# A change to a kernel

A Trainium2 kernel in raw Bass. Each change is traced through the code before it is run; then its result is given, and at the end why.

## The inputs

From the reference program:

~~~python
kernel_name = 'mk_gnn_resnorm_d2_gnn_r32_e9f945'
~~~

The reference program's inputs, by name, type and shape:

~~~text
x: float32 [3125, 128]
src: int32 [100000]
dst: int32 [100000]
edge_attr_16: float32 [100000, 16]
edge_weight: float32 [100000]
node_vec1: float32 [3125, 1]
L0_gnn_w_enc: float32 [128, 128]
L0_gnn_b_enc: float32 [128]
L0_gnn_g_enc: float32 [128]
L0_gnn_be_enc: float32 [128]
L0_gnn_w_time: float32 [32, 1]
L0_gnn_b_time: float32 [32]
L0_gnn_g_time: float32 [32]
L0_gnn_be_time: float32 [32]
L0_gnn_wm: float32 [2, 160, 320]
L0_gnn_bm: float32 [2, 160]
L0_gnn_gm: float32 [2, 160]
L0_gnn_bem: float32 [2, 160]
L0_gnn_wu: float32 [2, 160, 320]
L0_gnn_bu: float32 [2, 160]
L0_gnn_gu: float32 [2, 160]
L0_gnn_beu: float32 [2, 160]
L0_gnn_wg: float32 [2, 1, 160]
L0_gnn_bg: float32 [2, 1]
L0_gnn_w_out: float32 [128, 160]
L0_gnn_b_out: float32 [128]
L1_gnn_Wl: float32 [3, 128, 128]
L1_gnn_bl: float32 [3, 128]
L1_gnn_Wr: float32 [3, 128, 128]
L1_gnn_br: float32 [3, 128]
L1_gnn_We: float32 [3, 16, 128]
L1_gnn_att_w: float32 [3, 4, 32]
L1_gnn_bias: float32 [3, 128]
L1_gnn_gamma: float32 [3, 128]
L1_gnn_beta: float32 [3, 128]
L1_gnn_Wf: float32 [128, 128]
L1_gnn_bf: float32 [128]
~~~

## The kernel

This version passes the check below. Parts that the changes do not touch are left out, as marked.

~~~python
from contextlib import ExitStack
import concourse.bass as bass
from concourse import mybir
F32 = mybir.dt.float32
BF16 = mybir.dt.bfloat16
I32 = mybir.dt.int32
ALU = mybir.AluOpType
ACT = mybir.ActivationFunctionType
AX = mybir.AxisListType
N = 3125
E = 100000
B = 96
NB = 33
NP = B * NB
LASTB = N - (NB - 1) * B
C = 782
LASTC = E - 127 * C
T = 912
NQ = T // 4
ROWS = 128 * T
RW = 19
D = 160
BIG = -float(2 ** 100)
LN_EPS = 1e-5
INPUTS = [
# ... lines 26 to 29 left out
class Queues:
    def __init__(self, new_sem):
        self.new_sem = new_sem
        self.names = ["sync", "gpsimd", "scalar", "tensor", "vector"]
        self.sem = {n: new_sem("s_" + n) for n in self.names}
        self.count = dict.fromkeys(self.names, 0)
        self.todo = {n: [] for n in self.names}
        self.dcount = {}
    def op(self, eng, fn, *waits):
        self.count[eng] += 1
        self.todo[eng].append((fn, waits, self.sem[eng], 1))
        return (self.sem[eng], self.count[eng])
    def dma(self, eng, sem, fn, *waits):
        key = sem.name
        self.dcount[key] = self.dcount.get(key, 0) + 16
        self.todo[eng].append((fn, waits, sem, 16))
        return (sem, self.dcount[key])
    def replay(self, name, eng):
        seen = {}
        for fn, waits, sem, inc in self.todo[name]:
            for w in waits:
                if w is None:
                    continue
                s, v = w
                if seen.get(s.name, 0) < v:
                    eng.wait_ge(s, v)
                    seen[s.name] = v
            fn(eng).then_inc(sem, inc)
def gnn_program(nc, a, out):
    with ExitStack() as ctx:
        def sb(name, shape, dt=F32):
            return ctx.enter_context(nc.sbuf_tensor(name, shape, dt))
        def sem(name):
            return ctx.enter_context(nc.semaphore(name))
        q = Queues(sem)
        V = lambda fn, *w: q.op("vector", fn, *w)
        S = lambda fn, *w: q.op("scalar", fn, *w)
        P = lambda fn, *w: q.op("tensor", fn, *w)
        G = lambda fn, *w: q.op("gpsimd", fn, *w)
        rec_d = nc.dram_tensor("rec_d", (ROWS + 128, RW), F32).ap()
        ste_d = nc.dram_tensor("ste_d", (T // 8, 112, 1024), F32).ap()
        tabs_d = [nc.dram_tensor("ptab_d", (NP, D), F32).ap(), nc.dram_tensor("gtab_d", (NP, 132), F32).ap()]
        SRC = sb("SRC", [128, T], I32)
        DL = sb("DL", [128, T])
        W = sb("W", [128, T])
        PM = sb("PM", [128, T])
        BT = sb("BT", [1, NQ], I32)
        ident = sb("ident", [128, 128])
        identb = sb("identb", [128, 128], BF16)
        iota = sb("iota", [128, B])
        iotab = sb("iotab", [128, B], BF16)
        ones = sb("ones", [128, 128])
        rmask = sb("rmask", [B, 1])
        eps = sb("eps", [128, 1])
        AR = sb("AR", [128, 48840])
        PS = [ctx.enter_context(nc.psum_tensor(f"PS{i}", [128, 512], F32)) for i in range(8)]
        cur = [0]
        def carve(n, parts=128):
            r = AR[0:parts, cur[0]:cur[0] + n]
            cur[0] += n
            assert cur[0] <= 48840, cur[0]
            return r
        X = carve(NB * 128, B).rearrange("p (b f) -> p b f", f=128)
        H = carve(NB * D, B).rearrange("p (b f) -> p b f", f=D)
        Zf = carve(NB * 161, B)
        Z = Zf.rearrange("p (b f) -> p b f", f=161)
# ... lines 96 to 99 left out
        XJ = carve(32 * D)
        STE = carve(4 * 1024, 112).rearrange("p (g n) -> p g n", g=4)
        SQB = carve(4 * 384).rearrange("p (g k n) -> p g k n", g=4, k=4)
# ... lines 103 to 107 left out
        EB = carve(2 * 640).rearrange("p (g n) -> p g n", g=2)
        LB = carve(2 * 644).rearrange("p (g k n) -> p g k n", g=2, k=4)
        VB = carve(3 * 648).rearrange("p (g k n) -> p g k n", g=3, k=4)
        JK = carve(D)
        cur[0] = u0
        RL = carve(2 * 512).rearrange("p (g n) -> p g n", g=2)
        AB = carve(2 * 512).rearrange("p (g n) -> p g n", g=2)
        PX = carve(3 * 528).rearrange("p (g k h c) -> p g k h c", g=3, k=4, h=4)
        MB = carve(2 * 1024, B).bitcast(BF16).rearrange("p (g k h n) -> p g k h n", g=2, k=4, h=4)
        TR = carve(960, B).bitcast(BF16)
        NBB = carve(5 * 192).bitcast(BF16).rearrange("p (g k n) -> p g k n", g=5, k=4)
        AL = carve(6 * 16).rearrange("p (g n) -> p g n", g=6)
        HI = carve(3 * 8).bitcast(BF16).rearrange("p (g n) -> p g n", g=3)
        ARG = carve(3 * 16).rearrange("p (g n) -> p g n", g=3)
        SSQ = carve(4 * 8).rearrange("p (g n) -> p g n", g=4)
        MN = carve(5 * 4, B).rearrange("p (g n) -> p g n", g=5)
        DM = carve(5 * 4, B).rearrange("p (g n) -> p g n", g=5)
        R1 = carve(6 * 4, B).rearrange("p (g n) -> p g n", g=6)
        MT = carve(5 * 4, B).rearrange("p (g n) -> p g n", g=5)
        MALL = carve(34 * 4, B)
# ... lines 128 to 134 left out
        BPQ = carve(2 * D, 1)
        WU1 = carve(2 * 161)
        WU2 = carve(2 * 161, 32)
        BU = carve(161, 1)
        attB = gB[:, 0:128]
        att2B = nbeB[:, 0:128]
        WLx = WPQ1[:, 0:132]
        WEx = WPQ1[:, D:D + 132]
        nv = [carve(64, B) for _ in range(6)]
        end_carve = cur[0]
        one_row = ones[0:1, 0:B]
        c0 = G(lambda e: e.memset(ident[:, :], 0.0))
        c1 = G(lambda e: e.memset(ones[:, :], 1.0))
        c2 = G(lambda e: e.affine_select(out=ident[:, :], in_=ident[:, :], compare_op=ALU.not_equal, fill=1.0,
                                         base=0, pattern=[[-1, 128]], channel_multiplier=1), c0)
        c3 = G(lambda e: e.iota(iota[:, :], [[1, B]], base=0, channel_multiplier=0, allow_small_or_imprecise_dtypes=True))
        t_identb = V(lambda e: e.tensor_copy(identb[:, :], ident[:, :]), c2)
        t_iob = V(lambda e: e.tensor_copy(iotab[:, :], iota[:, :]), c3)
        t_eps = V(lambda e: e.memset(eps[:, :], LN_EPS))
        k = [0]
        def tmp(n, parts=128):
            r = AR[0:parts, k[0]:k[0] + n]
            k[0] += n
            assert k[0] <= 48840
            return r
        EA = tmp(C * 16)
        REC = tmp(C * RW)
# ... lines 162 to 174 left out
        PADT = tmp(57 * RW)
        LT = tmp(128)
        CG = tmp(34)
        CN = tmp(NB)
        NTi = tmp(NB).bitcast(I32)
        NT = tmp(NB)
        TE = tmp(NB)
        OFF = tmp(NB)
        BS = tmp(NB)
        tio = tmp(NQ, 1)
        tb = tmp(NQ, 1)
        RECv = REC.rearrange("p (c w) -> p c w", w=RW)
        s_ld = [sem(f"s_ld{i}") for i in range(4)]
# ... lines 188 to 210 left out
        g6 = G(lambda e: e.affine_select(out=LT, in_=LT, compare_op=ALU.is_gt, fill=0.0, base=0,
                                         pattern=[[1, 128]], channel_multiplier=-1), g6)
        g7 = G(lambda e: e.iota(tio, [[1, NQ]], base=0, channel_multiplier=0, allow_small_or_imprecise_dtypes=True))
        g8 = G(lambda e: e.memset(onesC, 1.0))
        g9 = G(lambda e: e.memset(rmask[:, :], 1.0))
# ... lines 216 to 220 left out
        for b in range(NB + 1):
            v = V(lambda e, b=b: e.tensor_scalar(ga, dstf, float(B * b), 0.0, ALU.is_ge, ALU.add,
                                                 accum_out=CG[:, b:b + 1]), v, v0)
        v = V(lambda e: e.tensor_tensor(CN, CG[:, 0:NB], CG[:, 1:NB + 1], ALU.subtract), v)
        P(lambda e: e.matmul(PS[0][:, 0:NB], LT, CN, start=True, stop=True), v, g6)
        p = P(lambda e: e.matmul(PS[1][:, 0:NB], ones[:, :], CN, start=True, stop=True), c1)
# ... lines 227 to 276 left out
        XO = AR[:, ring0:ring0 + 3 * 448].rearrange("p (g k w) -> p g k w", g=3, k=4)
        SG = STE
# ... lines 279 to 305 left out
        def load(dst, src, *waits):
            loading.append(q.dma("sync", s_w[wi[0]], lambda e: e.dma_start(dst, src), *waits))
        def loaded():
            t = loading[-1]
            loading.clear()
            wi[0] += 1
            return t
        node_sem_next = wi
        def row(v1):
            return v1.unsqueeze(0)
        def bc(v1, n):
            return v1.unsqueeze(0).to_broadcast([n, v1.shape[0]])
        def blocks(dst, src2d, width, *waits):
            load(dst[:, 0:NB - 1, :], src2d[0:(NB - 1) * B, :].rearrange("(b p) f -> p b f", p=B), *waits)
            load(dst[0:LASTB, NB - 1, :], src2d[(NB - 1) * B:N, :], *waits)
        def transpose_block(b, st, src, t_src_, ring1, ring2, two, bank, free):
            r = b % 3
            w = free.get(b - 3)
            p = P(lambda e: e.transpose(PS[bank][:, 0:B], src[:, b, 0:128], ident[0:B, 0:B]), t_src_, st.get("tf%d" % bank), c2)
            if two:
                p = P(lambda e: e.transpose(PS[bank][0:32, 128:128 + B], src[:, b, 128:D], ident[0:B, 0:B]))
            s = S(lambda e: e.activation(ring1[:, r, :], PS[bank][:, 0:B], ACT.Copy), p, w)
            if two:
                s = S(lambda e: e.activation(ring2[:, r, :], PS[bank][0:32, 128:128 + B], ACT.Copy))
            st["tf%d" % bank] = s
            return s
        def sumsq_norm(z3, width, sq, st, ssq, scale, *waits):
            v = V(lambda e: e.tensor_tensor(sq, z3, z3, ALU.mult), *waits)
            v = V(lambda e: e.tensor_reduce(ssq, sq, AX.X, ALU.add), v)
            s = S(lambda e: e.activation(ssq, ssq, ACT.Sqrt, bias=eps[0:B, :], scale=scale), v, t_eps)
            return V(lambda e: e.reciprocal(ssq, ssq), s)
        def mean_free(w3, d, width, *waits):
            v = V(lambda e: e.tensor_reduce(d, w3, AX.X, ALU.add), *waits)
            v = V(lambda e: e.tensor_scalar(d, d, 1.0 / width, None, ALU.mult), v)
            return V(lambda e: e.tensor_tensor(w3, w3, d.unsqueeze(2).to_broadcast(list(w3.shape)), ALU.subtract), v)
# ... lines 341 to 344 left out
        SQ = tab_flat[0:B, 0:NB * D].rearrange("p (b f) -> p b f", f=D)
        SQ128 = tab_flat[0:B, 0:NB * 128].rearrange("p (b f) -> p b f", f=128)
        TABQ = tab_flat.rearrange("p (b f) -> p b f", f=D)
# ... lines 348 to 355 left out
        WE = WU1[:, 0:128]
        BE = BU[:, 0:128]
        WT = WU2[0:2, 0:32]
# ... lines 359 to 366 left out
        ld = loaded()
# ... lines 368 to 392 left out
        XJ2 = XJ[:, 0:32 * 132].rearrange("p (g f) -> p g f", f=132)
        vw_ones = V(lambda e: e.memset(AR[:, z0:z0 + 1], 0.0), v_h)
        ENG = {"vector": mybir.EngineType.DVE, "tensor": mybir.EngineType.PE}
        def block_of(cache, name, j):
            g8 = j // 4
            if cache.get("g") != g8 and cache.get("h") != g8:
                cache["h"], cache["vh"] = cache.get("g"), cache.get("v")
                _, vs = nc.values_load_multi_w_load_instructions(
                    BT[0:1, g8 * 4:g8 * 4 + 4], engines=[ENG[name]], min_val=0, max_val=NB,
                    skip_runtime_bounds_check_because="a sum of NB comparisons, so 0 to NB")
                cache["g"], cache["v"] = g8, vs
            return (cache["v"] if cache["g"] == g8 else cache["vh"])[j % 4]
        edge_end = None
        for l in range(2):
# ... lines 407 to 457 left out
            cp, cv = {}, {}
            def need_ste(t, last_use, used):
                g8 = t // 8
                if g8 not in used:
                    used[g8] = q.dma("sync", s_ste[g8 % 4], lambda e: e.dma_start(STE[:, g8 % 4, :], ste_d[g8]),
                                     last_use.get(g8 - 4), *(ste_w[-4:] if g8 == 0 else []), td)
                return used[g8]
# ... lines 465 to 508 left out
                    def add(e, i=i):
                        o = ACC1[:, bass.ds(block_of(cv, "vector", i), 1), :]
                        return e.tensor_tensor(o, o, PS[4 + i % 3][0:B, 0:162].unsqueeze(1), ALU.add)
# ... lines 512 to 519 left out
            M = Z[:, :, 0:D]
# ... lines 521 to 527 left out
            U = acc_flat[:, 0:NB * 161].rearrange("p (b f) -> p b f", f=161)
# ... lines 529 to 556 left out
        BO = BPQ[:, 0:128]
# ... lines 558 to 560 left out
        ld = loaded()
        st = {}
        fr = {}
        fv = {}
        Z128 = Zf[:, 0:NB * 128].rearrange("p (b f) -> p b f", f=128)
        for b in range(NB):
            s = transpose_block(b, st, H, v_h, HT1, HT2, True, b % 2, fr)
            bk = 2 + b % 2
            o = PS[bk][0:B, 0:128]
            P(lambda e, b=b, o=o: e.matmul(o, HT1[:, b % 3, :], WO1, start=True, stop=False), s, ld, fv.get(b - 2))
            P(lambda e, b=b, o=o: e.matmul(o, HT2[:, b % 3, :], WO2, start=False, stop=False))
            fr[b] = P(lambda e, b=b, o=o: e.matmul(o, one_row, BO, start=False, stop=True))
            fv[b] = V(lambda e, b=b, o=o: e.tensor_copy(Z128[:, b, :], o), fr[b], v_h)
        bc33 = lambda v2: v2.unsqueeze(2).to_broadcast([B, NB, 128])
        bcF = lambda v2: v2.unsqueeze(1).to_broadcast([B, NB, 128])
        v = V(lambda e: e.tensor_tensor(SQ128, Z128, Z128, ALU.mult), fv[NB - 1])
        v = V(lambda e: e.tensor_reduce(n33, SQ128, AX.X, ALU.add), v)
        s = S(lambda e: e.activation(n33, n33, ACT.Sqrt), v)
        v = V(lambda e: e.tensor_scalar(n33, n33, 1e-12, None, ALU.max), s)
        v = V(lambda e: e.reciprocal(n33, n33), v)
        v = V(lambda e: e.tensor_tensor(Z128, Z128, bc33(n33), ALU.mult), v)
        def residual_norm(v):
            v = V(lambda e: e.tensor_tensor(X, X, Z128, ALU.add), v)
            v = V(lambda e: e.tensor_reduce(n33, X, AX.X, ALU.add), v)
            v = V(lambda e: e.tensor_scalar(n33, n33, 1.0 / 128, None, ALU.mult), v)
            v = V(lambda e: e.tensor_tensor(X, X, bc33(n33), ALU.subtract), v)
            r = sumsq_norm(X, 128, SQ128, {}, ssq33, 1.0 / 128, v)
            return V(lambda e: e.tensor_tensor(X, X, bc33(ssq33), ALU.mult), r)
        v_x = residual_norm(v)
        H2 = AR[0:B, NB * 128:NB * 128 + NB * 128].rearrange("p (b f) -> p b f", f=128)
        TABG = tab_flat[0:112, 0:34 * 132].rearrange("p (b f) -> p b f", f=132)
        Z132 = Zf[:, 0:NB * 132].rearrange("p (b f) -> p b f", f=132)
        ACC2 = acc_flat[:, 0:34 * 132].rearrange("p (b h c) -> p b h c", b=34, h=4)
        MALLv = MALL.rearrange("p (b h) -> p b h", h=4)
        WL = WPQ1[:, 0:128]
        BL = BPQ[:, 0:132]
        BR = BU[:, 0:132]
# ... lines 598 to 601 left out
        for l in range(3):
# ... lines 603 to 608 left out
            load(betB, bc(a["beta"][l], B))
            load(biB, bc(a["bias"][l], B))
            load(WEx[B:112, 0:128], a["We"][l], v_h, edge_end)
            ld = loaded()
            v = V(lambda e: e.tensor_scalar(att2B, attB, 0.2, None, ALU.mult), ld)
            v_a = V(lambda e: e.tensor_scalar(attB, attB, 0.8, None, ALU.mult), v)
            for w, lo, hi in ((WLx, 0, 128), (WRx, 0, 128), (BL, 0, 1), (BR, 0, 1), (WEx, B, 112)):
                w = w if lo else w[lo:hi, :]
                w = w[lo:hi, :] if lo else w
                v = V(lambda e, w=w, lo=lo, hi=hi: e.tensor_tensor(RL[lo:hi, 0, 0:128], w[:, 0:128], att2B[lo:hi, :], ALU.mult), v)
                v = V(lambda e, w=w, lo=lo, hi=hi: e.tensor_reduce(w[:, 128:132], RL[lo:hi, 0, 0:128].rearrange("p (h c) -> p h c", h=4), AX.X, ALU.add), v)
            v_t = V(lambda e: e.tensor_copy(TABG[B:112, :, :], WEx[B:112, :].unsqueeze(1).to_broadcast([16, 34, 132])), v, edge_end)
            ld = v_t
            V(lambda e: e.memset(TABG[0:B, NB, :], 0.0), v_h)
            V(lambda e: e.memset(acc_flat, 0.0))
            v_i = V(lambda e: e.memset(MALL, BIG))
            st = {}
            fr = {}
            fa = {}
            fv = {}
            for b in range(NB):
                s = transpose_block(b, st, hsrc, v_h, HT1, HT2, False, b % 2, fr)
                bk = 2 + b % 2
                bk2 = 4 + b % 2
                P(lambda e, b=b, bk=bk: e.matmul(PS[bk][0:B, 0:132], HT1[:, b % 3, :], WLx, start=True, stop=False), s, ld, fa.get(b - 2), v_h)
                P(lambda e, b=b, bk=bk: e.matmul(PS[bk][0:B, 0:132], one_row, BL, start=False, stop=True))
                P(lambda e, b=b, bk=bk2: e.matmul(PS[bk][0:B, 0:132], HT1[:, b % 3, :], WRx, start=True, stop=False), fv.get(b - 2))
                fr[b] = P(lambda e, b=b, bk=bk2: e.matmul(PS[bk][0:B, 0:132], one_row, BR, start=False, stop=True))
                fa[b] = S(lambda e, b=b, bk=bk: e.activation(Z132[:, b, :], PS[bk][0:B, 0:132], ACT.Copy), fr[b], v_h)
                fv[b] = V(lambda e, b=b, bk=bk2: e.tensor_copy(TABG[0:B, b, :], PS[bk][0:B, 0:132]), fr[b], edge_end)
            td = q.dma("sync", s_tab, lambda e: e.dma_start(tabs_d[1].rearrange("(b p) f -> p b f", p=B), Z132), fa[NB - 1], edge_end)
            gat, at, rt, alt, mut, lint, nbt, hit, mxp, mbt, trt, mnt, r1t, gp, argt, pt, pxt, sct, scs, act_ = ({} for _ in range(20))
            ste_t, ste_last, cp, cv, cs = {}, {}, {}, {}, {}
            bound = {}
            for j in range(NQ + 5):
                if j < NQ:
                    for t in range(4 * j, 4 * j + 4):
                        need_ste(min(t + 8, T - 1), ste_last, ste_t) if t else need_ste(0, ste_last, ste_t)
                        gat[t] = q.dma("gpsimd", s_g[t % 32], lambda e, t=t: e.indirect_dma_start(
                            out=XJ2[:, t % 32, :], out_offset=None, in_=tabs_d[1][:, :],
                            in_offset=bass.IndirectOffsetOnAxis(ap=SRC[:, t:t + 1], axis=0)),
                            td, pxt.get(j - 8))
                    for t in range(4 * j, 4 * j + 4):
                        o = PS[(t // 2) % 3][:, (t % 2) * 132:(t % 2 + 1) * 132]
                        P(lambda e, t=t, o=o, j=j: e.matmul(
                            o, STE[:, (t // 8) % 4, (t % 8) * 128:(t % 8 + 1) * 128],
                            TABG[:, bass.ds(block_of(cp, "tensor", j), 1), :], start=True, stop=False, skip_group_check=True),
                            need_ste(t, ste_last, ste_t), lint.get(t // 2 - 3), rt.get(t // 2 - 3), fv[NB - 1], ld)
                        at[t // 2] = P(lambda e, t=t, o=o: e.matmul(o, ident[:, :], XJ2[:, t % 32, :], start=False, stop=True, skip_group_check=True), gat[t])
                        if t % 2:
                            u = t // 2
                            rt[u] = S(lambda e, u=u, j=j: e.activation(
                                RL[:, j % 2, (u % 2) * 256:(u % 2) * 256 + 256].rearrange("p (k f) -> p k f", k=2),
                                PS[u % 3][:, 0:264].rearrange("p (k f) -> p k f", k=2)[:, :, 0:128], ACT.Relu), at[u], mut.get(j - 2), v_t)
                if 3 <= j <= NQ + 2:
                    i = j - 3
                    argt[i] = V(lambda e, i=i: e.tensor_tensor(ARG[:, i % 3, :], AL[:, i % 6, :], PS[5][:, 0:16], ALU.subtract), gp[i], pt.get(i - 3))
                    pt[i] = S(lambda e, i=i: e.activation(PX[:, i % 3, :, :, 32], ARG[:, i % 3, :].rearrange("p (k h) -> p k h", k=4), ACT.Exp), argt[i], scs.get(i - 3))
                if 2 <= j <= NQ + 1:
                    i = j - 2
                    m_ = MB[:, i % 2, :, :, :]
                    t1 = TR[:, 0:1024].rearrange("p (k h n) -> p k h n", k=2, h=4)
                    t2 = TR[:, 1024:1536].rearrange("p (h n) -> p h n", h=4)
                    t3 = TR[:, 1536:1792].rearrange("p (h n) -> p h n", h=4)
                    t4 = TR[:, 1792:1920].rearrange("p (h n) -> p h n", h=4)
                    v = trt[i] = V(lambda e, m_=m_: e.tensor_tensor(t1, m_[:, 0:2, :, :], m_[:, 2:4, :, :], ALU.max), mbt[i], mnt.get(i - 1))
                    v = V(lambda e: e.tensor_tensor(t2, t1[:, 0, :, :], t1[:, 1, :, :], ALU.max), v)
                    v = V(lambda e: e.tensor_tensor(t3, t2[:, :, 0:64], t2[:, :, 64:128], ALU.max), v)
                    v = V(lambda e: e.tensor_tensor(t4, t3[:, :, 0:32], t3[:, :, 32:64], ALU.max), v)
                    v = V(lambda e, i=i: e.tensor_reduce(MT[:, i % 5, :], t4, AX.X, ALU.max), v)
                    def mrow(e, i=i):
                        return MALLv[:, bass.ds(block_of(cv, "vector", i), 1), :]
                    mn = MN[:, i % 5, :].unsqueeze(1)
                    v = V(lambda e, i=i, mn=mn, mrow=mrow: e.tensor_tensor(mn, mrow(e), MT[:, i % 5, :].unsqueeze(1), ALU.max), v, v_i, gp.get(i - 5))
                    v = V(lambda e, i=i, mn=mn, mrow=mrow: e.tensor_tensor(DM[:, i % 5, :].unsqueeze(1), mrow(e), mn, ALU.subtract), v, r1t.get(i - 5))
                    mnt[i] = V(lambda e, mn=mn, mrow=mrow: e.tensor_copy(mrow(e), mn), v)
                    r1t[i] = S(lambda e, i=i: e.activation(R1[:, i % 6, :], DM[:, i % 5, :], ACT.Exp), mnt[i], act_.get(i - 6))
                    for kk in range(4):
                        t = 4 * i + kk
                        p = gp[i] = P(lambda e, i=i, kk=kk, t=t: e.matmul(
                            PS[5][:, kk * 4:kk * 4 + 4], STE[0:B, (t // 8) % 4, (t % 8) * 128:(t % 8 + 1) * 128],
                            MN[:, i % 5, :], start=True, stop=True, skip_group_check=True), mnt[i], argt.get(i - 1))
                        ste_last[t // 8] = p
                if 5 <= j:
                    i = j - 5
                    def scale(e, i=i):
                        o = ACC2[:, bass.ds(block_of(cs, "vector", i), 1), :, :]
                        return e.tensor_tensor(o, o, R1[:, i % 6, :].unsqueeze(1).unsqueeze(3).to_broadcast([B, 1, 4, 33]), ALU.mult)
                    def add(e, i=i):
                        o = ACC2[:, bass.ds(block_of(cs, "vector", i), 1), :, :]
                        return e.tensor_tensor(o, o, PS[6 + i % 2][0:B, 0:132].rearrange("p (a h c) -> p a h c", a=1, h=4), ALU.add)
                    v = V(scale, r1t[i], act_.get(i - 1))
                    act_[i] = V(add, v, scs[i])
                if 4 <= j <= NQ + 3:
                    i = j - 4
                    for kk in range(4):
                        scs[i] = P(lambda e, i=i, kk=kk: e.matmul(
                            PS[6 + i % 2][0:B, 0:132], SQB[:, i % 4, kk, :], PX[:, i % 3, kk, :, :].rearrange("p h c -> p (h c)"),
                            start=(kk == 0), stop=(kk == 3)), pxt[i], sct[i], act_.get(i - 2))
                if 1 <= j <= NQ:
                    i = j - 1
                    for kk in range(4):
                        t = 4 * i + kk
                        bk = 3 + t % 2
                        P(lambda e, i=i, kk=kk, bk=bk: e.matmul(
                            PS[bk][0:B, :].rearrange("p (h n) -> p h n", h=4), NBB[:, i % 5, kk, :],
                            identb[:, :].unsqueeze(1).to_broadcast([128, 4, 128]), start=True, stop=False, skip_group_check=True),
                            nbt[i], bound.get(t - 2), t_identb)
                        for h in range(4):
                            mxp[t] = P(lambda e, i=i, kk=kk, h=h, bk=bk: e.matmul(
                                PS[bk][0:B, h * 128:(h + 1) * 128], HI[:, i % 3, kk * 4 + h:kk * 4 + h + 1].to_broadcast([128, B]),
                                identb[:, :], start=False, stop=(h == 3), skip_group_check=True), hit[i])
                        mbt[i] = bound[t] = S(lambda e, i=i, kk=kk, bk=bk: e.activation(
                            MB[:, i % 2, kk, :, :].rearrange("p h n -> p (h n)"), PS[bk][0:B, :], ACT.Copy), mxp[t], trt.get(i - 2))
                if j < NQ:
                    for kk in range(4):
                        nbt[j] = V(lambda e, j=j, kk=kk: e.tensor_scalar(
                            NBB[:, j % 5, kk, :], iotab[:, :], DL[:, 4 * j + kk:4 * j + kk + 1], BIG, ALU.not_equal, ALU.mult),
                            mxp.get(4 * (j - 5) + 3), sct.get(j - 5), t_iob)
                    mut[j] = V(lambda e, j=j: e.tensor_tensor(
                        AB[:, j % 2, :].rearrange("p (k f) -> p k f", k=4), RL[:, j % 2, :].rearrange("p (k f) -> p k f", k=4),
                        attB.unsqueeze(1).to_broadcast([128, 4, 128]), ALU.mult), rt[2 * j], rt[2 * j + 1], v_a)
                    v = V(lambda e, j=j: e.tensor_reduce(AL[:, j % 6, :], AB[:, j % 2, :].rearrange("p (k f) -> p k f", f=32), AX.X, ALU.add), mut[j])
                    for u in (2 * j, 2 * j + 1):
                        al = AL[:, j % 6, (u % 2) * 8:(u % 2) * 8 + 8].rearrange("p (k h) -> p k h", k=2)
                        v1 = lint[u] = V(lambda e, u=u, al=al: e.tensor_tensor(
                            al, al, PS[u % 3][:, 0:264].rearrange("p (k f) -> p k f", k=2)[:, :, 128:132], ALU.add), v)
                    al = AL[:, j % 6, :].rearrange("p (k h) -> p k h", k=4)
                    alt[j] = V(lambda e, j=j, al=al: e.tensor_tensor(
                        al, al, PM[:, 4 * j:4 * j + 4].unsqueeze(2).to_broadcast([128, 4, 4]), ALU.add), v1)
                    hit[j] = V(lambda e, j=j: e.tensor_copy(HI[:, j % 3, :], AL[:, j % 6, :]), alt[j])
                if 3 <= j <= NQ + 2:
                    i = j - 3
                    sct[i] = S(lambda e, i=i: e.activation(
                        SQB[:, i % 4, :, :].rearrange("p k n -> p (k n)"), NBB[:, i % 5, :, :].rearrange("p k n -> p (k n)"),
                        ACT.Identity, bias=ones[:, 0:1], scale=-1.0 / BIG), nbt[i], scs.get(i - 4))
                    x0_ = (4 * i) % 32
                    pxt[i] = V(lambda e, i=i, x0_=x0_: e.tensor_tensor(
                        PX[:, i % 3, :, :, 0:32], XJ2[:, x0_:x0_ + 4, 0:128].rearrange("p k (h c) -> p k h c", h=4),
                        PX[:, i % 3, :, :, 32:33].to_broadcast([128, 4, 4, 32]), ALU.mult), pt[i])
            edge_end = act_[NQ - 1]
            O = H2
            A2 = ACC2[:, 0:NB, :, :]
            den = Zf[:, NB * 128:NB * 132].rearrange("p (b h) -> p b h", h=4)
            v = V(lambda e: e.tensor_scalar(den, A2[:, :, :, 32], 1e-16, None, ALU.add), edge_end, td)
            v = V(lambda e: e.reciprocal(den, den), v)
            Ov = O.rearrange("p b (h c) -> p b h c", h=4)
            for h in range(4):
                vv = V(lambda e, h=h: e.tensor_tensor(Ov[:, :, h, :], A2[:, :, h, 0:32], den[:, :, h:h + 1].to_broadcast([B, NB, 32]), ALU.mult), v, v_h)
            v = V(lambda e: e.tensor_tensor(O, O, bcF(biB), ALU.add), vv)
            v = V(lambda e: e.tensor_scalar(O[:, NB - 1, :], O[:, NB - 1, :], rmask[:, :], None, ALU.mult), v, g9)
            sm = RL[0:B, 0, 0:128]
            v = V(lambda e: e.tensor_reduce(sm, O.rearrange("p b f -> p f b"), AX.X, ALU.add), v)
            p = P(lambda e: e.matmul(PS[0][0:B, 0:128], ones[0:B, 0:B], sm, start=True, stop=True), v)
            v = V(lambda e: e.tensor_scalar(RL[0:B, 1, 0:128], PS[0][0:B, 0:128], 1.0 / N, None, ALU.mult), p)
            v = V(lambda e: e.tensor_tensor(O, O, bcF(RL[0:B, 1, 0:128]), ALU.subtract), v)
            v = V(lambda e: e.tensor_scalar(O[:, NB - 1, :], O[:, NB - 1, :], rmask[:, :], None, ALU.mult), v)
            v = V(lambda e: e.tensor_tensor(SQ128, O, O, ALU.mult), v)
            v = V(lambda e: e.tensor_reduce(sm, SQ128.rearrange("p b f -> p f b"), AX.X, ALU.add), v)
            p = P(lambda e: e.matmul(PS[0][0:B, 0:128], ones[0:B, 0:B], sm, start=True, stop=True), v)
            s = S(lambda e: e.activation(sm, PS[0][0:B, 0:128], ACT.Sqrt, bias=eps[0:B, :], scale=1.0 / N), p)
            v = V(lambda e: e.reciprocal(sm, sm), s)
            v = V(lambda e: e.tensor_tensor(sm, sm, gamB, ALU.mult), v)
            v = V(lambda e: e.tensor_tensor(O, O, bcF(sm), ALU.mult), v)
            v = V(lambda e: e.tensor_tensor(O, O, bcF(betB), ALU.add), v)
            v_h = V(lambda e: e.scalar_tensor_tensor(O, O, 0.02, O, ALU.mult, ALU.max), v)
            hsrc = H2
        load(WL, a["Wf"], v_h)
        load(BL[:, 0:128], row(a["bf"]))
        ld = loaded()
        st = {}
        fr = {}
        fv = {}
        for b in range(NB):
            s = transpose_block(b, st, hsrc, v_h, HT1, HT2, False, b % 2, fr)
            bk = 2 + b % 2
            o = PS[bk][0:B, 0:128]
            P(lambda e, b=b, o=o: e.matmul(o, HT1[:, b % 3, :], WL, start=True, stop=False), s, ld, fv.get(b - 2))
            fr[b] = P(lambda e, b=b, o=o: e.matmul(o, one_row, BL[:, 0:128], start=False, stop=True))
            fv[b] = V(lambda e, b=b, o=o: e.tensor_copy(Z128[:, b, :], o), fr[b], v_h)
        v = residual_norm(fv[NB - 1])
        s_o = sem("s_o")
        q.dma("sync", s_o, lambda e: e.dma_start(out[0:(NB - 1) * B, :].rearrange("(b p) f -> p b f", p=B), X[:, 0:NB - 1, :]), v)
# ... lines 792 to 794 left out
        def _(e):
            q.replay("gpsimd", e)
        @block.scalar
        def _(e):
            q.replay("scalar", e)
        @block.tensor
        def _(e):
            q.replay("tensor", e)
        @block.vector
        def _(e):
            q.replay("vector", e)
        @block.sync
        def _(e):
            q.replay("sync", e)
            e.wait_ge(s_o, fin[1])
def arrange(inputs):
# ... lines 811 to 814 left out
    h = lambda n: i["L1_gnn_" + n]
    return {
        "x": c(i["x"]), "src": c(i["src"]), "dst": c(i["dst"]), "ea": c(i["edge_attr_16"]), "ew": c(i["edge_weight"]),
        "tvec": c(i["node_vec1"].reshape(-1)), "w_encT": c(g("w_enc").T), "b_enc": c(g("b_enc")), "g_enc": c(g("g_enc")),
# ... lines 819 to 822 left out
        "Wl": c(h("Wl")), "bl": c(h("bl")), "Wr": c(h("Wr")), "br": c(h("br")), "We": c(h("We")),
        "att": c(h("att_w").reshape(3, -1)), "bias": c(h("bias")), "gamma": c(h("gamma")), "beta": c(h("beta")),
        "Wf": c(h("Wf")), "bf": c(h("bf")),
    }
def kernel(**inputs):
# ... lines 828 to 833 left out
    for name, arr in arrange(inputs).items():
        arrays[f"in_{name}"] = arr
        aps[name] = nc.dram_tensor(f"in_{name}", arr.shape, _mybir.dt.from_np(arr.dtype), kind="ExternalInput").ap()
    o = nc.dram_tensor("out_0", (N, 128), F32, kind="ExternalOutput").ap()
# ... lines 838 to 841 left out
~~~

## The check

Each version is built for the chip and then run in the instruction-level simulator with its race detector on. The run must end, and the outputs must be finite and agree with the reference within bounds. A version can fail by a data race, a semaphore race, a deadlock, NaN or inf, wrong values, a read of memory that it has not written, or a refusal by the build. The simulator fills memory that was never written with NaN and refuses most reads of bytes that still belong to an earlier tile.

## Change 1, to the kernel above

~~~diff
--- before.py
+++ after.py
@@ -115,8 +115,8 @@
         PX = carve(3 * 528).rearrange("p (g k h c) -> p g k h c", g=3, k=4, h=4)
         MB = carve(2 * 1024, B).bitcast(BF16).rearrange("p (g k h n) -> p g k h n", g=2, k=4, h=4)
         TR = carve(960, B).bitcast(BF16)
-        NBB = carve(5 * 192).bitcast(BF16).rearrange("p (g k n) -> p g k n", g=5, k=4)
-        AL = carve(6 * 16).rearrange("p (g n) -> p g n", g=6)
+        NBB = carve(7 * 192).bitcast(BF16).rearrange("p (g k n) -> p g k n", g=7, k=4)
+        AL = carve(7 * 16).rearrange("p (g n) -> p g n", g=7)
         HI = carve(3 * 8).bitcast(BF16).rearrange("p (g n) -> p g n", g=3)
         ARG = carve(3 * 16).rearrange("p (g n) -> p g n", g=3)
         SSQ = carve(4 * 8).rearrange("p (g n) -> p g n", g=4)
@@ -140,8 +140,9 @@
         att2B = nbeB[:, 0:128]
         WLx = WPQ1[:, 0:132]
         WEx = WPQ1[:, D:D + 132]
-        nv = [carve(64, B) for _ in range(6)]
+        nv = [carve(34, B) for _ in range(4)]
         end_carve = cur[0]
+        print('END',end_carve)
         one_row = ones[0:1, 0:B]
         c0 = G(lambda e: e.memset(ident[:, :], 0.0))
         c1 = G(lambda e: e.memset(ones[:, :], 1.0))
@@ -639,8 +640,7 @@
             td = q.dma("sync", s_tab, lambda e: e.dma_start(tabs_d[1].rearrange("(b p) f -> p b f", p=B), Z132), fa[NB - 1], edge_end)
             gat, at, rt, alt, mut, lint, nbt, hit, mxp, mbt, trt, mnt, r1t, gp, argt, pt, pxt, sct, scs, act_ = ({} for _ in range(20))
             ste_t, ste_last, cp, cv, cs = {}, {}, {}, {}, {}
-            bound = {}
-            for j in range(NQ + 5):
+            for j in range(NQ + 7):
                 if j < NQ:
                     for t in range(4 * j, 4 * j + 4):
                         need_ste(min(t + 8, T - 1), ste_last, ste_t) if t else need_ste(0, ste_last, ste_t)
@@ -648,104 +648,139 @@
                             out=XJ2[:, t % 32, :], out_offset=None, in_=tabs_d[1][:, :],
                             in_offset=bass.IndirectOffsetOnAxis(ap=SRC[:, t:t + 1], axis=0)),
                             td, pxt.get(j - 8))
-                    for t in range(4 * j, 4 * j + 4):
-                        o = PS[(t // 2) % 3][:, (t % 2) * 132:(t % 2 + 1) * 132]
-                        P(lambda e, t=t, o=o, j=j: e.matmul(
+                def pair(u):
+                    for t in (2 * u, 2 * u + 1):
+                        o = PS[u % 3][:, (t % 2) * 132:(t % 2 + 1) * 132]
+                        P(lambda e, t=t, o=o: e.matmul(
                             o, STE[:, (t // 8) % 4, (t % 8) * 128:(t % 8 + 1) * 128],
-                            TABG[:, bass.ds(block_of(cp, "tensor", j), 1), :], start=True, stop=False, skip_group_check=True),
-                            need_ste(t, ste_last, ste_t), lint.get(t // 2 - 3), rt.get(t // 2 - 3), fv[NB - 1], ld)
-                        at[t // 2] = P(lambda e, t=t, o=o: e.matmul(o, ident[:, :], XJ2[:, t % 32, :], start=False, stop=True, skip_group_check=True), gat[t])
-                        if t % 2:
-                            u = t // 2
-                            rt[u] = S(lambda e, u=u, j=j: e.activation(
-                                RL[:, j % 2, (u % 2) * 256:(u % 2) * 256 + 256].rearrange("p (k f) -> p k f", k=2),
-                                PS[u % 3][:, 0:264].rearrange("p (k f) -> p k f", k=2)[:, :, 0:128], ACT.Relu), at[u], mut.get(j - 2), v_t)
-                if 3 <= j <= NQ + 2:
-                    i = j - 3
-                    argt[i] = V(lambda e, i=i: e.tensor_tensor(ARG[:, i % 3, :], AL[:, i % 6, :], PS[5][:, 0:16], ALU.subtract), gp[i], pt.get(i - 3))
+                            TABG[:, bass.ds(block_of(cp, "tensor", t // 4), 1), :], start=True, stop=False, skip_group_check=True),
+                            need_ste(t, ste_last, ste_t), lint.get(u - 3), rt.get(u - 3), fv[NB - 1], ld)
+                        at[u] = P(lambda e, t=t, o=o: e.matmul(o, ident[:, :], XJ2[:, t % 32, :], start=False, stop=True, skip_group_check=True), gat[t])
+                    rt[u] = S(lambda e: e.activation(
+                        RL[:, (u // 2) % 2, (u % 2) * 256:(u % 2) * 256 + 256].rearrange("p (k f) -> p k f", k=2),
+                        PS[u % 3][:, 0:264].rearrange("p (k f) -> p k f", k=2)[:, :, 0:128], ACT.Relu), at[u], mut.get(u // 2 - 2), v_t)
+                def spread(t):
+                    i, kk, bk = t // 4, t % 4, 3 + t % 2
+                    P(lambda e: e.matmul(
+                        PS[bk][0:B, :].rearrange("p (h n) -> p h n", h=4), NBB[:, i % 7, kk, :],
+                        identb[:, :].unsqueeze(1).to_broadcast([128, 4, 128]), start=True, stop=False, skip_group_check=True),
+                        nbt[i], mbt.get(t - 2), t_identb)
+                    for h in range(4):
+                        mxp[t] = P(lambda e, h=h: e.matmul(
+                            PS[bk][0:B, h * 128:(h + 1) * 128], HI[:, i % 3, kk * 4 + h:kk * 4 + h + 1].to_broadcast([128, B]),
+                            identb[:, :], start=False, stop=(h == 3), skip_group_check=True), hit[i])
+                    mbt[t] = S(lambda e: e.activation(
+                        MB[:, i % 2, kk, :, :].rearrange("p h n -> p (h n)"), PS[bk][0:B, :], ACT.Copy), mxp[t], trt.get(i - 2))
+                if 5 <= j <= NQ + 4:
+                    i = j - 5
+                    argt[i] = V(lambda e, i=i: e.tensor_tensor(
+                        ARG[:, i % 3, :], AL[:, i % 7, :], PS[5][:, 0:16], ALU.subtract), gp[i], pt.get(i - 3))
+                if 4 <= j <= NQ + 3:
+                    i = j - 4
+                    r1t[i] = S(lambda e, i=i: e.activation(R1[:, i % 6, :], DM[:, i % 5, :], ACT.Exp), mnt[i], act_.get(i - 6))
+                mx = 2 <= j <= NQ + 1
+                if mx:
+                    spread(4 * j - 8)
+                    spread(4 * j - 7)
+                if 5 <= j <= NQ + 4:
+                    i = j - 5
                     pt[i] = S(lambda e, i=i: e.activation(PX[:, i % 3, :, :, 32], ARG[:, i % 3, :].rearrange("p (k h) -> p k h", k=4), ACT.Exp), argt[i], scs.get(i - 3))
-                if 2 <= j <= NQ + 1:
-                    i = j - 2
-                    m_ = MB[:, i % 2, :, :, :]
-                    t1 = TR[:, 0:1024].rearrange("p (k h n) -> p k h n", k=2, h=4)
-                    t2 = TR[:, 1024:1536].rearrange("p (h n) -> p h n", h=4)
-                    t3 = TR[:, 1536:1792].rearrange("p (h n) -> p h n", h=4)
-                    t4 = TR[:, 1792:1920].rearrange("p (h n) -> p h n", h=4)
-                    v = trt[i] = V(lambda e, m_=m_: e.tensor_tensor(t1, m_[:, 0:2, :, :], m_[:, 2:4, :, :], ALU.max), mbt[i], mnt.get(i - 1))
-                    v = V(lambda e: e.tensor_tensor(t2, t1[:, 0, :, :], t1[:, 1, :, :], ALU.max), v)
-                    v = V(lambda e: e.tensor_tensor(t3, t2[:, :, 0:64], t2[:, :, 64:128], ALU.max), v)
-                    v = V(lambda e: e.tensor_tensor(t4, t3[:, :, 0:32], t3[:, :, 32:64], ALU.max), v)
-                    v = V(lambda e, i=i: e.tensor_reduce(MT[:, i % 5, :], t4, AX.X, ALU.max), v)
-                    def mrow(e, i=i):
-                        return MALLv[:, bass.ds(block_of(cv, "vector", i), 1), :]
-                    mn = MN[:, i % 5, :].unsqueeze(1)
-                    v = V(lambda e, i=i, mn=mn, mrow=mrow: e.tensor_tensor(mn, mrow(e), MT[:, i % 5, :].unsqueeze(1), ALU.max), v, v_i, gp.get(i - 5))
-                    v = V(lambda e, i=i, mn=mn, mrow=mrow: e.tensor_tensor(DM[:, i % 5, :].unsqueeze(1), mrow(e), mn, ALU.subtract), v, r1t.get(i - 5))
-                    mnt[i] = V(lambda e, mn=mn, mrow=mrow: e.tensor_copy(mrow(e), mn), v)
-                    r1t[i] = S(lambda e, i=i: e.activation(R1[:, i % 6, :], DM[:, i % 5, :], ACT.Exp), mnt[i], act_.get(i - 6))
+                if j < NQ:
+                    pair(2 * j)
+                if mx:
+                    spread(4 * j - 6)
+                if j < NQ:
+                    pair(2 * j + 1)
+                if mx:
+                    spread(4 * j - 5)
+                if 5 <= j <= NQ + 4:
+                    i = j - 5
+                    sct[i] = S(lambda e, i=i: e.activation(
+                        SQB[:, i % 4, :, :].rearrange("p k n -> p (k n)"), NBB[:, i % 7, :, :].rearrange("p k n -> p (k n)"),
+                        ACT.Identity, bias=ones[:, 0:1], scale=-1.0 / BIG), nbt[i], scs.get(i - 4))
+                if 4 <= j <= NQ + 3:
+                    i = j - 4
                     for kk in range(4):
                         t = 4 * i + kk
-                        p = gp[i] = P(lambda e, i=i, kk=kk, t=t: e.matmul(
+                        gp[i] = P(lambda e, i=i, kk=kk, t=t: e.matmul(
                             PS[5][:, kk * 4:kk * 4 + 4], STE[0:B, (t // 8) % 4, (t % 8) * 128:(t % 8 + 1) * 128],
                             MN[:, i % 5, :], start=True, stop=True, skip_group_check=True), mnt[i], argt.get(i - 1))
-                        ste_last[t // 8] = p
-                if 5 <= j:
-                    i = j - 5
-                    def scale(e, i=i):
-                        o = ACC2[:, bass.ds(block_of(cs, "vector", i), 1), :, :]
-                        return e.tensor_tensor(o, o, R1[:, i % 6, :].unsqueeze(1).unsqueeze(3).to_broadcast([B, 1, 4, 33]), ALU.mult)
-                    def add(e, i=i):
-                        o = ACC2[:, bass.ds(block_of(cs, "vector", i), 1), :, :]
-                        return e.tensor_tensor(o, o, PS[6 + i % 2][0:B, 0:132].rearrange("p (a h c) -> p a h c", a=1, h=4), ALU.add)
-                    v = V(scale, r1t[i], act_.get(i - 1))
-                    act_[i] = V(add, v, scs[i])
-                if 4 <= j <= NQ + 3:
-                    i = j - 4
+                        ste_last[t // 8] = gp[i]
+                if 6 <= j <= NQ + 5:
+                    i = j - 6
                     for kk in range(4):
                         scs[i] = P(lambda e, i=i, kk=kk: e.matmul(
                             PS[6 + i % 2][0:B, 0:132], SQB[:, i % 4, kk, :], PX[:, i % 3, kk, :, :].rearrange("p h c -> p (h c)"),
                             start=(kk == 0), stop=(kk == 3)), pxt[i], sct[i], act_.get(i - 2))
-                if 1 <= j <= NQ:
-                    i = j - 1
-                    for kk in range(4):
-                        t = 4 * i + kk
-                        bk = 3 + t % 2
-                        P(lambda e, i=i, kk=kk, bk=bk: e.matmul(
-                            PS[bk][0:B, :].rearrange("p (h n) -> p h n", h=4), NBB[:, i % 5, kk, :],
-                            identb[:, :].unsqueeze(1).to_broadcast([128, 4, 128]), start=True, stop=False, skip_group_check=True),
-                            nbt[i], bound.get(t - 2), t_identb)
-                        for h in range(4):
-                            mxp[t] = P(lambda e, i=i, kk=kk, h=h, bk=bk: e.matmul(
-                                PS[bk][0:B, h * 128:(h + 1) * 128], HI[:, i % 3, kk * 4 + h:kk * 4 + h + 1].to_broadcast([128, B]),
-                                identb[:, :], start=False, stop=(h == 3), skip_group_check=True), hit[i])
-                        mbt[i] = bound[t] = S(lambda e, i=i, kk=kk, bk=bk: e.activation(
-                            MB[:, i % 2, kk, :, :].rearrange("p h n -> p (h n)"), PS[bk][0:B, :], ACT.Copy), mxp[t], trt.get(i - 2))
+                def mask(kk):
+                    if j < NQ:
+                        nbt[j] = V(lambda e, j=j: e.tensor_scalar(
+                            NBB[:, j % 7, kk, :], iotab[:, :], DL[:, 4 * j + kk:4 * j + kk + 1], BIG, ALU.not_equal, ALU.mult),
+                            mxp.get(4 * (j - 7) + 3), sct.get(j - 7), t_iob)
+                tree = 3 <= j <= NQ + 2
+                i = j - 3
+                m_ = MB[:, i % 2, :, :, :]
+                t1 = TR[:, 0:1024].rearrange("p (k h n) -> p k h n", k=2, h=4)
+                t2 = TR[:, 1024:1536].rearrange("p (h n) -> p h n", h=4)
+                t3 = TR[:, 1536:1792].rearrange("p (h n) -> p h n", h=4)
+                t4 = TR[:, 1792:1920].rearrange("p (h n) -> p h n", h=4)
+                mn = MN[:, i % 5, :].unsqueeze(1)
+                def mrow(e, i=i):
+                    return MALLv[:, bass.ds(block_of(cv, "vector", i), 1), :]
+                if tree:
+                    v = trt[i] = V(lambda e, m_=m_: e.tensor_tensor(t1, m_[:, 0:2, :, :], m_[:, 2:4, :, :], ALU.max), mbt[4 * i + 3], mnt.get(i - 1))
+                mask(0)
+                if tree:
+                    v = V(lambda e: e.tensor_tensor(t2, t1[:, 0, :, :], t1[:, 1, :, :], ALU.max), v)
+                mask(1)
+                if tree:
+                    v = V(lambda e: e.tensor_tensor(t3, t2[:, :, 0:64], t2[:, :, 64:128], ALU.max), v)
+                mask(2)
+                if tree:
+                    v = V(lambda e: e.tensor_tensor(t4, t3[:, :, 0:32], t3[:, :, 32:64], ALU.max), v)
+                mask(3)
                 if j < NQ:
-                    for kk in range(4):
-                        nbt[j] = V(lambda e, j=j, kk=kk: e.tensor_scalar(
-                            NBB[:, j % 5, kk, :], iotab[:, :], DL[:, 4 * j + kk:4 * j + kk + 1], BIG, ALU.not_equal, ALU.mult),
-                            mxp.get(4 * (j - 5) + 3), sct.get(j - 5), t_iob)
                     mut[j] = V(lambda e, j=j: e.tensor_tensor(
                         AB[:, j % 2, :].rearrange("p (k f) -> p k f", k=4), RL[:, j % 2, :].rearrange("p (k f) -> p k f", k=4),
                         attB.unsqueeze(1).to_broadcast([128, 4, 128]), ALU.mult), rt[2 * j], rt[2 * j + 1], v_a)
-                    v = V(lambda e, j=j: e.tensor_reduce(AL[:, j % 6, :], AB[:, j % 2, :].rearrange("p (k f) -> p k f", f=32), AX.X, ALU.add), mut[j])
+                if tree:
+                    v = V(lambda e, i=i: e.tensor_reduce(MT[:, i % 5, :], t4, AX.X, ALU.max), v)
+                if j < NQ:
+                    va = V(lambda e, j=j: e.tensor_reduce(AL[:, j % 7, :], AB[:, j % 2, :].rearrange("p (k f) -> p k f", f=32), AX.X, ALU.add), mut[j])
+                if tree:
+                    v = V(lambda e, i=i, mn=mn, mrow=mrow: e.tensor_tensor(mn, mrow(e), MT[:, i % 5, :].unsqueeze(1), ALU.max), v, v_i, gp.get(i - 5))
+                if 7 <= j:
+                    i7 = j - 7
+                    def scale(e, i=i7):
+                        o = ACC2[:, bass.ds(block_of(cs, "vector", i), 1), :, :]
+                        return e.tensor_tensor(o, o, R1[:, i % 6, :].unsqueeze(1).unsqueeze(3).to_broadcast([B, 1, 4, 33]), ALU.mult)
+                    def add(e, i=i7):
+                        o = ACC2[:, bass.ds(block_of(cs, "vector", i), 1), :, :]
+                        return e.tensor_tensor(o, o, PS[6 + i % 2][0:B, 0:132].rearrange("p (a h c) -> p a h c", a=1, h=4), ALU.add)
+                    vs = V(scale, r1t[i7], act_.get(i7 - 1))
+                if tree:
+                    v = V(lambda e, i=i, mn=mn, mrow=mrow: e.tensor_tensor(DM[:, i % 5, :].unsqueeze(1), mrow(e), mn, ALU.subtract), v, r1t.get(i - 5))
+                if j < NQ:
                     for u in (2 * j, 2 * j + 1):
-                        al = AL[:, j % 6, (u % 2) * 8:(u % 2) * 8 + 8].rearrange("p (k h) -> p k h", k=2)
-                        v1 = lint[u] = V(lambda e, u=u, al=al: e.tensor_tensor(
-                            al, al, PS[u % 3][:, 0:264].rearrange("p (k f) -> p k f", k=2)[:, :, 128:132], ALU.add), v)
-                    al = AL[:, j % 6, :].rearrange("p (k h) -> p k h", k=4)
+                        al = AL[:, j % 7, (u % 2) * 8:(u % 2) * 8 + 8].rearrange("p (k h) -> p k h", k=2)
+                        va2 = lint[u] = V(lambda e, u=u, al=al: e.tensor_tensor(
+                            al, al, PS[u % 3][:, 0:264].rearrange("p (k f) -> p k f", k=2)[:, :, 128:132], ALU.add), va)
+                if tree:
+                    mnt[i] = V(lambda e, mn=mn, mrow=mrow: e.tensor_copy(mrow(e), mn), v)
+                if j < NQ:
+                    al = AL[:, j % 7, :].rearrange("p (k h) -> p k h", k=4)
                     alt[j] = V(lambda e, j=j, al=al: e.tensor_tensor(
-                        al, al, PM[:, 4 * j:4 * j + 4].unsqueeze(2).to_broadcast([128, 4, 4]), ALU.add), v1)
-                    hit[j] = V(lambda e, j=j: e.tensor_copy(HI[:, j % 3, :], AL[:, j % 6, :]), alt[j])
-                if 3 <= j <= NQ + 2:
-                    i = j - 3
-                    sct[i] = S(lambda e, i=i: e.activation(
-                        SQB[:, i % 4, :, :].rearrange("p k n -> p (k n)"), NBB[:, i % 5, :, :].rearrange("p k n -> p (k n)"),
-                        ACT.Identity, bias=ones[:, 0:1], scale=-1.0 / BIG), nbt[i], scs.get(i - 4))
+                        al, al, PM[:, 4 * j:4 * j + 4].unsqueeze(2).to_broadcast([128, 4, 4]), ALU.add), va2)
+                if 5 <= j <= NQ + 4:
+                    i = j - 5
                     x0_ = (4 * i) % 32
                     pxt[i] = V(lambda e, i=i, x0_=x0_: e.tensor_tensor(
                         PX[:, i % 3, :, :, 0:32], XJ2[:, x0_:x0_ + 4, 0:128].rearrange("p k (h c) -> p k h c", h=4),
                         PX[:, i % 3, :, :, 32:33].to_broadcast([128, 4, 4, 32]), ALU.mult), pt[i])
+                if j < NQ:
+                    hit[j] = V(lambda e, j=j: e.tensor_copy(HI[:, j % 3, :], AL[:, j % 7, :]), alt[j], mxp.get(4 * (j - 3) + 3))
+                if 7 <= j:
+                    act_[i7] = V(add, vs, scs[i7])
             edge_end = act_[NQ - 1]
             O = H2
             A2 = ACC2[:, 0:NB, :, :]
~~~

### Trace

1. Hunks, in order.
- Hunk 1: `NBB` goes from 5 to 7 slots, `AL` from 6 to 7; later carves shift by 400 words.
- Hunk 2: `nv` shrinks from 6×64 to 4×34 words; a print is added.
- Hunk 3: `bound` is removed; `j` runs to `NQ + 6` = 234.
- Hunk 4: new stage offsets: gather, `pair`, `mask`, `mut`..`hit` at j; `spread` j-2; tree j-3; `r1t`, `gp` j-4; `argt`, `pt`, `sct`, `pxt` j-5; `scs` j-6; `scale`/`add` j-7. Touches `PS[0..7]`, the rings, `STE`, `XJ2`, `s_ste`, `s_g`, `block_of`.

2. Space. Growth 384+16 = 400; saving 384-136 = 248; net +152 words. The total cannot be formed. The users of `nv` are left out; 34 words cover `NB` = 33. No new operand kind appears.

3. Dictionary lookups. `argt[j-5]` needs `gp[j-5]` (trip j-1); `r1t[j-4]` needs `mnt` (j-1); `spread` needs `nbt`, `hit` (j-2); `trt[j-3]` needs `mbt[4i+3]` (j-1); `scs[j-6]` needs `pxt`, `sct` (j-1). `mask` binds `kk` as an argument. At j=234, `i7` = 227 = NQ-1, so `edge_end` exists. All keys are present.

4. `block_of` caches. `cv` sees i = j-3, `cs` sees j-7 for both `scale` and `add`, `cp` sees `t // 4`; each rises monotonically, and two groups are cached. Closed.

5. Deadlock? `op` waits take tokens already recorded, so every wait points to an earlier position in one global recording order. No cycle can form. A `.get` that returns `None` too early drops a wait, so the timing of the `.get`s is tested next.

6. `.get` timing.
- `pxt.get(j - 8)`: recorded at j-3. XJ2 slot t%32 was last read by `pxt[j-8]`, and by `at`, which `pxt` follows through `pt`, `argt`, `gp`, later on PE.
- `lint.get(u - 3)`: u=2j gives 2j-3, u=2j+1 gives 2j-2; both are from trip ≤ j-1.
- `mut.get(u // 2 - 2)`, `mbt.get(t - 2)`: present; for t=4j-6, `mbt[4j-8]` was recorded earlier in the trip.
- `trt.get(i - 2)` with i=j-2: `trt[j-4]`, trip j-1. It guards `MB` slot i%2.
- `argt.get(i - 1)` in `gp[j-4]`: `argt[j-5]`, top of this trip. `PS[5]` closed.
- `scs.get(i - 3)`, `scs.get(i - 4)`, `sct.get(j - 7)`, `gp.get(i - 5)`, `r1t.get(i - 5)`: all older trips.
- `act_.get(i - 2)` in `scs[j-6]`: `act_[j-8]`, end of trip j-1. It guards `PS[6 + i % 2]`.
- `act_.get(i - 6)` in `r1t[j-4]`: `act_[j-10]`, whose `add` waits on `scale`, the last user of R1 slot i%6.
None is dropped.

7. `STE` ring, 4 slots. At trip j=2m, t=8m, `need_ste(t+8)` loads group m+1 and waits on `last_use.get(m-3)`. Group m-3 is read by `gp[2m-6]` and `gp[2m-5]`. `gp[i]` is recorded at trip i+4: `gp[2m-5]` at 2m-1, before 2m. So `ste_last[m-3]` holds the final reader. With m=3: group 4 loads at j=6, after `gp[1]` (j=5). The margin is zero but sufficient. The same wait leaves one DMA in flight per `s_ste` slot, since `gp` on PE follows the matmul that waited on the previous load.

8. `AL` ring of 7. `va` at trip j writes slot j%7, whose last reader is `argt[j-7]` (trip j-2). `va` waits on `mut[j]`, a later vector count than `argt[j-7]`; the skill page "PSUM — Partial Sum Buffer" gives the VectorE queue as strict FIFO. `argt[i]` reads `AL` from trip i with no direct wait, but the vector engine has already waited on `alt[j-1]` at `hit[j-1]`, a count above `alt[i]`. Ordered.

9. Interleaved vector chains. In `t1`→`t2`→`t3`→`t4`→`MT`→`mn`→`DM`→`mnt` each step after `t1` waits on `v`; `va`, `va2`, `vs` are separate names, so no chain is clobbered. `alt` waits on `va2` = `lint[2j+1]`, a count above `lint[2j]`. `mrow` of trip i reads after `mnt.get(i - 1)`, waited at `trt[i]`. `scale` waits on `act_[i7-1]`. `HI` slot j%3 gains `mxp.get(4 * (j - 3) + 3)`, recorded at j-1. `pxt[i]` writes `PX` columns 0:32 after `pt[i]`, which waits on `scs[i-3]`. `NBB` reads wait on `nbt[i]`, the fourth mask's token.

10. `PS[u % 3]`, ScalarE against VectorE. `rt[u]` reads columns 0:128, `lint[u]` reads 128:132 of the same bank. The same page states that two readers on one bank × quadrant collide. `lint[u]` waits on `va`, which waits on `mut[j]`, which waits on `rt[2j]`, `rt[2j+1]`. `lint` also follows `at[u]` that way. PE rewrites the bank only after `lint[u-3]` and `rt[u-3]`. No overlap.

11. Accumulation bits. `spread` now interleaves with `pair` on PE, but in banks 3/4 against 0-2; each group completes before the next `start=True` in its bank. In `pair`, the second tile's start clears bits only after the first tile's group ended. `gp` uses `start=True, stop=True`; data of earlier columns stays.

12. First trips against the node phase. Old order put `pair` first; `spread(0)` now comes at j=2, after `pair(0..3)` whose first matmul waits on `fv[NB - 1]`, and PE matmuls complete in order. Bank 3 was read by `fa[31]` on ScalarE: `gat[0]` waits on `td`, which waits on `fa[NB - 1]`, and `at[0]` waits on `gat[0]`. Banks 0/1 were read by transpose copies, which precede `fr[32]` and `fv[32]`. Covered.

13. `ARG` and `RL`/`AB`. `argt[i]` waits on `pt[i-3]`; `AB` slot j%2 was read by `va` of j-2, and `hit[j-1]`'s wait lies above it. `rt` writes `RL` after `mut[j-2]`.

14. Tail. `edge_end` = `act_[227]` follows `scs[227]`, `pxt[227]`, `sct[227]`, `pt[227]`; the last `mbt`, `rt`, `r1t[227]` precede `pt[227]` on ScalarE (`r1t[227]` at j=231, `pt[227]` at j=232). Every access of the loop ends before the epilogue.

15. Weighing. No printed line shows a dropped wait, a cycle or a changed value. The riskiest access is the `STE` reload over a slot that `gp` now reads two trips later; `ste_last[t // 8] = gp[i]` at trip 2m-1 closes it. The unseen users of `nv` and the `carve` assert remain open. The forecast is a pass.

Verdict before the run: it passes the check (chance of passing: 80 in 100).

### Result

The version passed the check.

## Why change 1 passed

A near version failed with a data race:

~~~text
PsumBankConflict: PSUM bank conflict (core 0): PE WRITE(PS5) and the earlier DVE READ(PS5) both use PSUM bank 5, partitions 0-31, and nothing orders them: the earlier instruction is DVE instruction #6092 and engine PE is only synchronized with DVE instructions through #6089.
Prior Instruction I-109595 : DVE TensorTensor wait:S[s_tensor]>=7876 out=[dt.float32@AR_set+45789:[[48840, 128], [1, 16]]] in=[dt.float32@AR_set+45653:[[48840, 128], [1, 16]], dt.float32@PS5_set:[[512, 128], [1, 16]]] op=AluOpType.subtract  update:S[s_vector]++1
[cut]
~~~

From that version to this one:

~~~diff
--- before.py
+++ after.py
@@ -675,5 +675,5 @@
                     i = j - 5
                     argt[i] = V(lambda e, i=i: e.tensor_tensor(
-                        ARG[:, i % 3, :], AL[:, i % 7, :], PS[5][:, (i % 2) * 16:(i % 2) * 16 + 16], ALU.subtract), gp[i], pt.get(i - 3))
+                        ARG[:, i % 3, :], AL[:, i % 7, :], PS[5][:, 0:16], ALU.subtract), gp[i], pt.get(i - 3))
                 if 4 <= j <= NQ + 3:
                     i = j - 4
@@ -704,6 +704,6 @@
                         t = 4 * i + kk
                         gp[i] = P(lambda e, i=i, kk=kk, t=t: e.matmul(
-                            PS[5][:, (i % 2) * 16 + kk * 4:(i % 2) * 16 + kk * 4 + 4], STE[0:B, (t // 8) % 4, (t % 8) * 128:(t % 8 + 1) * 128],
-                            MN[:, i % 5, :], start=True, stop=True, skip_group_check=True), mnt[i], argt.get(i - 2))
+                            PS[5][:, kk * 4:kk * 4 + 4], STE[0:B, (t // 8) % 4, (t % 8) * 128:(t % 8 + 1) * 128],
+                            MN[:, i % 5, :], start=True, stop=True, skip_group_check=True), mnt[i], argt.get(i - 1))
                         ste_last[t // 8] = gp[i]
                 if 6 <= j <= NQ + 5:
~~~

The tightest place is `PS[5]`, written by PE in `gp[i]` and read by VectorE in `argt[i]`. In the new order trip j records `argt[j-5]` at its top and `gp[j-4]` later in the same trip. The wait `argt.get(i - 1)` on the `gp` matmul is therefore `argt[j-5]`, the latest read of the bank, and PE writes only after it ends. `argt[i]` in turn waits on `gp[i]`.

The near version split the bank into halves, `(i % 2) * 16`, and relaxed the wait to `argt.get(i - 2)`. Then `gp[i]` could write one half while `argt[i-1]` read the other. Its message names PE WRITE(PS5) against DVE READ(PS5), and the prior instruction is a subtract of 16 columns from `PS5_set`, the form of `argt`. The cut message does not print the PE instruction; `gp` is the only PE write to `PS[5]` in the loop, so it is likely that one.

The rule comes from the Trainium skill, "PSUM — Partial Sum Buffer": two engines on one bank and 32-partition quadrant collide even at disjoint columns, with wrong data for the reader, so the guard goes by bank, not by address. The message applies the same rule. The chip was not run.

The trace in hindsight. The deciding step was 6: it tested `argt.get(i - 1)` in `gp[j-4]`, found `argt[j-5]` already recorded at the top of the trip, and closed `PS[5]`. That is the wait whose relaxation failed in the near version. Step 15 named the `STE` reload as the riskiest access instead; its count holds (`gp[2m-5]` recorded at trip 2m-1). Step 2 rested on left-out lines: the users of `nv` and the arena total. The pass settles both for this check: the shrunken `nv` suffices and the `carve` assert holds with 152 more words.

To carry over. When pipeline stages are shifted and PE writes a PSUM bank that VectorE or ScalarE reads, check that the write waits on the latest recorded read of that bank; alternating column ranges inside one bank does not allow an older wait.
